# A change to a kernel

A Trainium2 kernel in raw Bass for eight cores. Each change is traced through the code before it is run; then its result is given, and at the end why.

## The inputs

From the reference program:

~~~python
kernel_name = 'mk_adj_seq_d4_adj_r2_3fea8d'
~~~

The reference program's inputs, by name, type and shape, before any split over the cores:

~~~text
x: float32 [8, 1024, 256]
adj: int32 [8, 1024, 1024]
L0_gnn_ln1_g: float32 [256]
L0_gnn_ln1_b: float32 [256]
L0_gnn_ln2_g: float32 [256]
L0_gnn_ln2_b: float32 [256]
L0_gnn_wq: float32 [256, 256]
L0_gnn_bq: float32 [256]
L0_gnn_wk: float32 [256, 256]
L0_gnn_bk: float32 [256]
L0_gnn_wv: float32 [256, 256]
L0_gnn_bv: float32 [256]
L0_gnn_wo: float32 [256, 256]
L0_gnn_bo: float32 [256]
L0_gnn_w1: float32 [256, 1024]
L0_gnn_b1: float32 [1024]
L0_gnn_w2: float32 [1024, 256]
L0_gnn_b2: float32 [256]
L1_gnn_W: float32 [512, 256]
L1_gnn_b: float32 [256]
L1_gnn_gamma: float32 [256]
L1_gnn_beta: float32 [256]
L2_gnn_Wq: float32 [256, 256]
L2_gnn_Wk: float32 [256, 256]
L2_gnn_Wv: float32 [256, 256]
L2_gnn_Wo: float32 [256, 256]
L2_gnn_bo: float32 [256]
L2_gnn_gamma: float32 [256]
L2_gnn_beta: float32 [256]
L3_gnn_Wq: float32 [2, 128, 256]
L3_gnn_bq: float32 [2, 128]
L3_gnn_Wk: float32 [2, 128, 256]
L3_gnn_bk: float32 [2, 128]
L3_gnn_Wc: float32 [2, 256, 256]
L3_gnn_ln_g: float32 [2, 256]
L3_gnn_ln_b: float32 [2, 256]
~~~

## The kernel

This version passes the check below. Parts that the changes do not touch are left out, as marked.

~~~python
import concourse.bass as bass
from concourse import mybir
from contextlib import ExitStack
F32 = mybir.dt.float32
F32R = mybir.dt.float32r
I32 = mybir.dt.int32
ALU = mybir.AluOpType
ACT = mybir.ActivationFunctionType
P = 128
D = 256
DC = D // P
BIG = 1.0e30
# ... lines 13 to 43 left out
class FirstNorm:
    def __init__(self, nc, ctx, x, z, tiles):
# ... lines 46 to 49 left out
        self.stats_part, self.stats_done, self.c_part, self.c_done, self.z_done = (
            nc.alloc_semaphore(name=f"first_{n}") for n in ("stats_part", "stats_done", "c_part", "c_done", "z_done"))
# ... lines 52 to 71 left out
class AttentionWeights:
    def __init__(self, nc, ctx, tag, wq, wk, wv, wo, bq, bk, bo, gamma, beta, score_scale, preload=None):
        def sb(name, shape, dt=F32):
            return ctx.enter_context(nc.sbuf_tensor(f"{tag}_{name}", shape, dt))
# ... lines 76 to 79 left out
        self.raw = preload.w_fold if preload else [sb(f"w_raw{i}", [P, DC, w.shape[1]]) for i, w in enumerate(self.sources)]
        QW = D if self.folded else P
        self.wq, self.wv = ([sb(f"{n}_{part}", [P, DC, w], F32R) for part in ("hi", "lo")] for n, w in (("wq", QW), ("wv", D)))
# ... lines 83 to 89 left out
        self.w_in, self.w_ps, self.w_part = (nc.alloc_semaphore(name=f"{tag}_{n}") for n in ("w_in", "w_ps", "w_part"))
# ... lines 91 to 94 left out
        for raw, w in [] if self.preload else zip(self.raw, self.sources):
# ... lines 96 to 131 left out
def attention_layers(nc, consts, x_in, x_other, out, stored, mask, xT, weights, N):
    T = N // P
    HALF = 512
    L = len(weights)
    RING = 3
    QC = [DC if w.folded else 1 for w in weights]
    order = []
# ... lines 139 to 142 left out
    order[0] = order[0][TURNED_BEFORE // 2:]
# ... lines 144 to 149 left out
    with nc.cleanup_on_exit(), ExitStack() as ctx:
        def sb(name, shape, dt=F32):
            return ctx.enter_context(nc.sbuf_tensor(f"att_{name}", shape, dt))
        def pb(name, shape):
            return ctx.enter_context(nc.psum_tensor(f"att_{name}", shape, F32))
        def sem(name):
            return nc.alloc_semaphore(name=f"att_{name}")
        ident, small = consts
# ... lines 158 to 160 left out
        kT = [(xT_hi, xT_lo) if w.folded else k_own for w in weights]
        v_hi, v_lo = sb("v_hi", [P, T, DV], F32R), sb("v_lo", [P, T, DV], F32R)
        score = [sb(f"score{j}", [P, N]) for j in range(2)]
        prob = [sb(f"prob{j}", [P, T, P]) for j in range(2)]
# ... lines 165 to 171 left out
        ps_s = [pb(f"ps_s{j}", [P, N]) for j in range(2)]
        ps_t = pb("ps_t", [P, N])
        ps_o = pb("ps_o", [P, HALF])
        ps_p = pb("ps_p", [P, HALF])
        ring = [ps_p[:], ps_t[:, 0:HALF], ps_t[:, HALF:2 * HALF]]
# ... lines 177 to 198 left out
        def _(pool):
            def p_low(g):
                pool.wait_ge(prob_high, 2 * g + 2)
                for k in (2, 3):
                    part = slice(k * T // 4, (k + 1) * T // 4)
# ... lines 204 to 239 left out
        def _(act):
            def high(l, i):
                kind, n, w = order[l][i], base[l] + i, weights[l]
# ... lines 243 to 285 left out
        def _(pe):
            def three(out, l_hi, l_lo, r_hi, r_lo, n, last):
                pe.matmul(out, l_hi, r_hi, start=(n == 0), stop=False)
                pe.matmul(out, l_hi, r_lo, start=False, stop=False)
                return pe.matmul(out, l_lo, r_hi, start=False, stop=(n == last))
            def fill(l, i):
                kind, n, w, j = order[l][i], base[l] + i, weights[l], order[l][i][1]
# ... lines 293 to 338 left out
            def turn(g):
# ... lines 340 to 348 left out
            def weigh(g):
                if g == 0:
                    pe.wait_ge(ones_made, 3)
                else:
                    pe.wait_ge(out_read, g)
                for k in range(T):
                    if k == 0:
                        pe.wait_ge(prob_low_1, g + 1)
                    elif k == T // 2 or k == 3 * T // 4:
                        pe.wait_ge(prob_low_2, 2 * g + 4 * k // T - 1)
                    mm = three(ps_o[:, 0:DV], prob_hi[g % 2][:, k, :], prob_lo[g % 2][:, k, :], v_hi[:, k, :], v_lo[:, k, :],
                               k, T - 1)
                mm.then_inc(out_full, 1)
# ... lines 362 to 378 left out
        def _(dve):
# ... lines 380 to 383 left out
            def low(l, i):
                kind, n, w = order[l][i], base[l] + i, weights[l]
# ... lines 386 to 481 left out
def direction_layer(nc, tag, consts, nextT, x_tok, x_new, adj, mask, adjT, w_parts, bias, gamma, beta, N):
    T = N // P
    XB, YB = T // 2, T
    NP = XB + YB
    RING = 4
    HALF = 512
    NEXT = TURNED_BEFORE // 2
    with nc.cleanup_on_exit(), ExitStack() as ctx:
        def sb(name, shape, dt=F32):
            return ctx.enter_context(nc.sbuf_tensor(f"{tag}_{name}", shape, dt))
        def pb(name, shape):
            return ctx.enter_context(nc.psum_tensor(f"{tag}_{name}", shape, F32))
        def sem(name):
            return nc.alloc_semaphore(name=f"{tag}_{name}")
        w_hi, w_lo = w_parts
        bias_row, gamma_row, beta_row = sb("bias_row", [P, D]), sb("gamma_row", [P, D]), sb("beta_row", [P, D])
        ident, small = consts
# ... lines 499 to 508 left out
        ring = [pb(f"ring{i}", [P, HALF]) for i in range(RING)]
        ps_o = [pb(f"ps_o{i}", [P, 2, HALF]) for i in range(2)]
# ... lines 511 to 561 left out
        def _(act):
            def high(n):
# ... lines 564 to 590 left out
        def _(pe):
            def three(out, l_hi, l_lo, r_hi, r_lo, n, last):
                pe.matmul(out, l_hi, r_hi, start=(n == 0), stop=False)
                pe.matmul(out, l_hi, r_lo, start=False, stop=False)
                return pe.matmul(out, l_lo, r_hi, start=False, stop=(n == last))
            def turn(n, src, i):
# ... lines 597 to 620 left out
            for n in range(NP):
                if n >= RING:
                    pe.wait_ge(proj_lo, n - RING + 1)
# ... lines 624 to 639 left out
        def _(dve):
# ... lines 641 to 645 left out
            def low(n):
# ... lines 647 to 658 left out
            def finish(t):
                j = t % 2
                dve.wait_ge(out_full, t + 1)
                dve.tensor_scalar(cnt[:], ps_o[j][:, :, D:D + 1], TINY, None, ALU.add).then_inc(fin_part, 1)
# ... lines 663 to 665 left out
                dve.scalar_tensor_tensor(mean1[:], ps_o[j][:, 0, 0:D], inv[:, 0, :], bias_row[:], ALU.mult, ALU.add).then_inc(fin_part, 1)
                dve.wait_ge(fin_part, 5 * t + 3)
                dve.scalar_tensor_tensor(mean12[:], ps_o[j][:, 1, 0:D], inv[:, 1, :], mean1[:], ALU.mult, ALU.add).then_inc(fin_part, 1)
# ... lines 669 to 671 left out
                dve.scalar_tensor_tensor(y[:], mean12[:], 0.0, x_tok[:, t, :], ALU.max, ALU.add).then_inc(out_read, 1)
# ... lines 673 to 691 left out
            low(NP + NEXT - 1)
            dve.wait_ge(fin_part, 5 * T + 1)
            dve.wait_ge(rstd_part, 3 * T - 1)
            dve.scalar_tensor_tensor(x_new[:, T - 1, :], y[:], ln_c[:, 1:2], beta_row[:], ALU.mult, ALU.add).then_inc(new_done, 1)
# ... lines 696 to 706 stand in the diff
            return ctx.enter_context(nc.sbuf_tensor(f"{tag}_{name}", shape, dt))
        self.N = N
# ... lines 709 to 711 left out
        self.adj_in = [nc.alloc_semaphore(name=f"{tag}_adj_in{j}") for j in range(2)]
        self.mask_made, self.edge_made, self.bias_made = (
            nc.alloc_semaphore(name=f"{tag}_{n}") for n in ("mask_made", "edge_made", "bias_made"))
# ... lines 715 to 719 left out
    def make_edges(self, act, g, part):
# ... lines 721 to 723 left out
        half = slice(part * self.N // 2, (part + 1) * self.N // 2)
        act.activation(self.edges[g % 2][:, half], self.bias[g % 2][:, half].bitcast(I32), ACT.Square, scale=EDGE ** 0.5)\
           .then_inc(self.edge_made, 1)
# ... lines 727 to 739 stand in the diff
    RING = 7
# ... lines 741 to 748 stand in the diff
            return ctx.enter_context(nc.sbuf_tensor(f"{tag}_{name}", shape, dt))
        def sem(name):
            return nc.alloc_semaphore(name=f"{tag}_{name}")
# ... lines 752 to 761 left out
        bv_row, v_bias = sb("bv_row", [P, D]), sb("v_bias", [P, D])
        ident, small = consts
# ... lines 764 to 766 left out
        ring = [ctx.enter_context(nc.psum_tensor(f"{tag}_ring{i}", [P, HALF], F32)) for i in range(RING)]
        ps_c = ctx.enter_context(nc.psum_tensor(f"{tag}_ps_c", [P, HALF], F32))
        names = ("vec_in bv_in ready vec_turned col_made gain_made wide_made shift_qk shift_v by_dim_made sum_made ordered qk_bias_made v_bias_made "
                 "w_scaled w_high w_split full high low stat_part stats_done rstd_part rstd_done z_done")
        (vec_in, bv_in, ready, vec_turned, col_made, gain_made, wide_made, shift_qk, shift_v, by_dim_made, sum_made, ordered, qk_bias_made, v_bias_made,
         w_scaled, w_high, w_split, full, high, low, stat_part, stats_done, rstd_part, rstd_done, z_done) = (sem(n) for n in names.split())
        x_loaded = [sem(f"x_loaded{j}") for j in range(XQ)]
        w_in = [sem(f"w_in{i}") for i in range(3)]
        x_t = x_in[0].rearrange("(t p) d -> p t d", p=P)
        block = ctx.enter_context(nc.Block())
        def in_heads(w):
            return w[:].rearrange("p c (m r d) -> p (c m) r d", m=DC, r=GROUP)
        def by_head(w, i):
            return in_heads(w) if i == 2 else w[:].rearrange("p c (m d r) -> p (c m) r d", m=DC, r=GROUP)
        @block.sync
        def _(sp):
# ... lines 783 to 799 stand in the diff
            for k, value in enumerate((-0.5, -1.0, EPS)):
                pool.memset(small[:, k:k + 1], value).then_inc(ready, 1)
            pool.wait_ge(ready, 4)
            pool.affine_select(out=ident[:], in_=ident[:], compare_op=ALU.not_equal, fill=1.0,
                               base=0, pattern=[[-1, P]], channel_multiplier=1).then_inc(ready, 1)
            for j in range(2):
                half = slice(j * HT, (j + 1) * HT)
                e = [small[:, k:k + 1].to_broadcast([P, HT]) for k in range(3)]
                pool.wait_ge(stats_done, (j + 1) * HT)
                pool.tensor_tensor(ln_c[:, 0, half], mean_var[:, half, 1], e[2], ALU.add).then_inc(rstd_part, 1)
# ... lines 810 to 818 left out
        def _(act):
            for i, vector in enumerate((g1, b1, bq, bk)):
                act.dma_start(vec_rows[:, i, :], vector.rearrange("(c p) -> c p", p=P)).then_inc(vec_in, 16)
            def normalise(j):
                act.wait_ge(rstd_done, j + 1)
                for t in range(j * HT, (j + 1) * HT):
# ... lines 825 to 833 stand in the diff
                    act.activation(zT_hi[:, :, ts], ring[n % RING][:].rearrange("p (c n) -> p c n", c=DC), ACT.Identity).then_inc(high, 1)
# ... lines 835 to 845 stand in the diff
        def _(pe):
            def three(out, l_hi, l_lo, r_hi, r_lo, n, last):
                pe.matmul(out, l_hi, r_hi, start=(n == 0), stop=False)
                pe.matmul(out, l_hi, r_lo, start=False, stop=False)
                return pe.matmul(out, l_lo, r_hi, start=False, stop=(n == last))
            def shift_columns(i):
                pe.wait_ge(col_made, 1)
                pe.wait_ge(w_in[i], 16)
                for m in range(DC):
                    for c in range(DC):
                        mm = pe.matmul(ps_c[:, 8 + i * DC + m:9 + i * DC + m],
                                       w_raw[i][:, c, m * P:(m + 1) * P], col[:, 1, c:c + 1], start=(c == 0), stop=(c == DC - 1))
# ... lines 858 to 864 stand in the diff
            for i in range(4):
                mm = pe.transpose(ps_c[:, i * DC:(i + 1) * DC], vec_rows[:, i, :], ident[0:DC, 0:DC])
            mm.then_inc(vec_turned, 1)
            for n, tile in enumerate(SEQ):
                kind = tile[0]
                ps = ring[n % RING]
                if n >= RING:
                    pe.wait_ge(low, n - RING + 1)
# ... lines 873 to 878 left out
                elif kind == "V":
                    if tile[1] == 0:
                        pe.wait_ge(w_split, 3)
                        pe.wait_ge(wide_made, DC)
                        pe.wait_ge(qk_bias_made, 2)
                        for c in range(DC):
                            mm = pe.matmul(ps_c[:, D:2 * D], shift_wide[:, c, :], w_raw[2][:, c, :], start=(c == 0), stop=(c == DC - 1))
                        mm.then_inc(shift_v, 1)
                    for r in range(2):
                        t = 2 * tile[1] + r
                        ts = slice(t * P, (t + 1) * P)
                        for c in range(DC):
                            mm = three(ps[:, r * D:(r + 1) * D], zT_hi[:, c, ts], zT_lo[:, c, ts], w_hi[2][:, c, :],
                                       w_lo[2][:, c, :], c, DC - 1)
# ... lines 893 to 910 stand in the diff
                tiles = range(j * HT, (j + 1) * HT)
                for t in tiles:
# ... lines 913 to 918 left out
            def high_weights(i):
                dve.wait_ge(w_in[i], 16)
# ... lines 921 to 936 stand in the diff
            statistics(0)
            dve.wait_ge(vec_turned, 1)
            dve.tensor_copy(col[:], ps_c[:, 0:4 * DC].rearrange("p (i c) -> p i c", i=4)).then_inc(col_made, 1)
            statistics(1)
            dve.wait_ge(col_made, 1)
            dve.tensor_scalar(q_gain[:], col[:, 0, :], SCALE, None, ALU.mult).then_inc(gain_made, 1)
# ... lines 943 to 987 stand in the diff
    NG = H // GROUP
    STEPS = T * H
    LAST = STEPS - 1
    with nc.cleanup_on_exit(), ExitStack() as ctx:
        def sb(name, shape, dt=F32):
            return ctx.enter_context(nc.sbuf_tensor(f"{tag}_{name}", shape, dt))
        def pb(name, shape):
            return ctx.enter_context(nc.psum_tensor(f"{tag}_{name}", shape, F32))
        def sem(name):
            return nc.alloc_semaphore(name=f"{tag}_{name}")
        wo_raw, wo_hi, wo_lo = sb("wo_raw", [P, DC, D]), sb("wo_hi", [P, DC, D], F32R), sb("wo_lo", [P, DC, D], F32R)
        bo_row = sb("bo_row", [P, D])
        ident = consts[0]
        score = [sb(f"score{i}", [P, N]) for i in range(3)]
        row_min = [sb(f"row_min{i}", [P, 1]) for i in range(3)]
        prob = [sb(f"prob{i}", [P, N]) for i in range(2)]
        sums = [sb(f"sums{j}", [P, H]) for j in range(3)]
        probT = [sb(f"probT{m}", [P, GROUP, T, P]) for m in range(2)]
        outT = sb("outT", [P, NG, P])
# ... lines 1007 to 1015 stand in the diff
         group_out, raw_done, raw_turned, inv_done, att_done, attT_full, attT_high, attT_low, wo_full, x_done, res_ready) = (sem(n) for n in names.split())
# ... lines 1017 to 1037 stand in the diff
            pool.wait_ge(w_part, 1)
            pool.tensor_tensor(wo_lo[:], wo_raw[:], wo_hi[:].bitcast(F32), ALU.subtract).then_inc(w_split, 1)
            for g in range(3, T):
# ... lines 1041 to 1043 left out
        def _(act):
            def exps(n):
# ... lines 1046 to 1048 left out
                g, h = divmod(n, H)
                act.activation(prob[n % 2][:], score[n % 3][:], ACT.Exp, bias=row_min[n % 3][:], scale=-1.0,
                               accum_out=sums[g % 3][:, h:h + 1]).then_inc(exp_done, 1)
# ... lines 1052 to 1064 stand in the diff
                g, h = divmod(n, H)
                if n < LAST:
# ... lines 1067 to 1075 stand in the diff
                    first_norm.normalise(act, h - H // 2)
            att_high(T - 2)
            raw_out(T - 1)
            att_high(T - 1)
        @block.tensor
        def _(pe):
            def three(out, l_hi, l_lo, r_hi, r_lo, n, last):
                pe.matmul(out, l_hi, r_hi, start=(n == 0), stop=False)
                pe.matmul(out, l_hi, r_lo, start=False, stop=False)
# ... lines 1085 to 1136 stand in the diff
            for n in range(STEPS):
                g, h = divmod(n, H)
# ... lines 1139 to 1158 stand in the diff
        @block.vector
        def _(dve):
            def take(n):
                g, h = divmod(n, H)
# ... lines 1163 to 1166 left out
                    dve.wait_ge(exp_done, n - 2)
                dve.tensor_tensor_reduce(score[n % 3][:], ps_s[n % 2][:], bias.bias[g % 2][:], 1.0, 3.0e38, ALU.add, ALU.min,
                                         row_min[n % 3][:]).then_inc(taken, 1)
# ... lines 1170 to 1205 stand in the diff
                    first_norm.statistics(dve, h - H // 2)
                if g == T - 1 and h == 0:
                    first_norm.aggregate(dve)
            att_low(T - 2)
            add_residual(T - 2)
            average(T - 1)
# ... lines 1212 to 1215 left out
def mlp_layer(nc, tag, consts, x_tok, x_out, preload, following, w_dir_parts, N):
    HALF = 512
    CT = HALF // P
    NC = N // HALF
    with nc.cleanup_on_exit(), ExitStack() as ctx:
        def sb(name, shape, dt=F32):
            return ctx.enter_context(nc.sbuf_tensor(f"{tag}_{name}", shape, dt))
        def pb(name, shape):
            return ctx.enter_context(nc.psum_tensor(f"{tag}_{name}", shape, F32))
        def sem(name):
            return nc.alloc_semaphore(name=f"{tag}_{name}")
        ident, small = consts
# ... lines 1228 to 1230 left out
        x_c, x_new = ([x[:, c * CT:(c + 1) * CT, :] for c in range(NC)] for x in (x_tok, x_out))
# ... lines 1232 to 1239 left out
        ps_o = [pb(f"ps_o{i}", [P, HALF]) for i in range(2)]
# ... lines 1241 to 1243 left out
        (w_part, w1_high, w_split, w2_high, w2_split, z_full, zT_made, zT_high, zT_low, h_full, h_gelu, h_high, h_low_d, h_low_p,
         stat_part, stats_done, rstd_part, rstd_done, z_done, res_done, out_full, x_done) = (sem(n) for n in names.split())
# ... lines 1246 to 1250 left out
        def _(pool):
            half, minus, eps = (small[:, k:k + 1].to_broadcast([P, CT]) for k in range(3))
            def norm_consts(c):
                pool.wait_ge(stats_done, c * CT)
                pool.tensor_tensor(ln_c[:, 0, :], mean_var[:, :, 1], eps, ALU.add).then_inc(rstd_part, 1)
# ... lines 1256 to 1261 left out
            def residual(c):
                if c > 0:
                    pool.wait_ge(z_done, CT * c)
                pool.tensor_tensor(x_c[c], x_c[c], b2_row[:].unsqueeze(1).to_broadcast([P, CT, D]), ALU.add).then_inc(res_done, 1)
            pool.wait_ge(w1_high, 1)
            pool.tensor_tensor(w1_lo[:], w1_raw, w1_hi[:].bitcast(F32), ALU.subtract).then_inc(w_split, 1)
# ... lines 1268 to 1277 left out
        def _(act):
# ... lines 1279 to 1284 left out
            act.activation(w1_hi[:], w1_raw, ACT.Identity).then_inc(w1_high, 1)
            split_high(0)
            act.activation(w2_hi[:], w2_raw, ACT.Identity).then_inc(w2_high, 1)
# ... lines 1288 to 1301 left out
        def _(pe):
            def three(out, l_hi, l_lo, r_hi, r_lo, n, last):
                pe.matmul(out, l_hi, r_hi, start=(n == 0), stop=False)
                pe.matmul(out, l_hi, r_lo, start=False, stop=False)
                return pe.matmul(out, l_lo, r_hi, start=False, stop=(n == last))
            def turn(c):
# ... lines 1308 to 1316 left out
            pe.wait_ge(w_split, 1)
            for c in range(NC):
# ... lines 1319 to 1329 left out
                for t in range(CT):
# ... lines 1331 to 1333 left out
                    if n >= 2:
                        pe.wait_ge(x_done, n - 1)
# ... lines 1336 to 1342 left out
        def _(dve):
# ... lines 1344 to 1365 left out
            for c in range(NC):
                last = c == NC - 1
# ... lines 1368 to 1383 left out
                for t in range(CT):
# ... lines 1385 to 1387 left out
                    dve.tensor_tensor(x_new[c][:, t, :], ps_o[t % 2][:, 0:D], x_c[c][:, t, :], ALU.add).then_inc(x_done, 1)
def graph_net(nc, x, adj, adj_turned, ln1_g, ln1_b, ln2_g, ln2_b, wq0, bq0, wk0, bk0, wv0, bv0, wo0, bo0, w1, b1, w2, b2,
              w_dir, b_dir, gamma1, beta1, wq2, wk2, wv2, wo2, bo2, gamma2, beta2, wq3, bq3, wk3, bk3, wc3, gamma3, beta3,
              out):
    B, N, _ = x.shape
    out_stored = nc.alloc_semaphore(name="out_stored")
    T = N // P
    L, _, F = wq3.shape
    with ExitStack() as tokens:
        x_a, x_b = (tokens.enter_context(nc.sbuf_tensor(f"x_{n}", [P, T, D], F32)) for n in "ab")
        consts = [tokens.enter_context(nc.sbuf_tensor(n, [P, w], F32)) for n, w in (("ident", P), ("small", 3))]
        preload = Preload(nc, tokens, N, w1, w2, (wq2, wk2, wv2, wo2), w_dir, ln2_g, ln2_b, b1, b2)
        with ExitStack() as heads:
            qT, kT = (preload.parts(i, N) for i in range(2))
# ... lines 1402 to 1408 stand in the diff
            heads_attend(nc, "heads", consts, x_a, x_b, qT, kT, q_stack, k_stack, qk_in, v, bias, preload, first_norm, wo0, bo0, N)
        fold = AttentionWeights(nc, tokens, "fold_w", wq2, wk2, wv2, wo2, None, None, bo2, gamma2, beta2, float(D) ** -0.5, preload)
        w_dir_parts = [tokens.enter_context(nc.sbuf_tensor(f"w_dir_{part}", [P, 2, DC, D], F32R)) for part in ("hi", "lo")]
        mlp_layer(nc, "mlp", consts, x_b, x_a, preload, fold, w_dir_parts, N)
        xT = [tokens.enter_context(nc.sbuf_tensor(f"xT_{part}", [P, DC, N], F32R)) for part in ("hi", "lo")]
        direction_layer(nc, "dir", consts, xT, x_a, x_b, adj, preload.mask, adj_turned, w_dir_parts, b_dir, gamma1, beta1, N)
        last = [AttentionWeights(nc, tokens, f"att{k}_w", wq3[k], wk3[k], wc3[k], None, bq3[k], bk3[k], None, gamma3[k],
# ... lines 1416 to 1425 left out
        args.append(nc.dram_tensor(name, list(shape), dtype, kind="ExternalInput").ap())
    args.append(nc.dram_tensor("out", list(shapes["x"][0]), F32, kind="ExternalOutput").ap())
    graph_net(nc, *args)
def kernel(**inputs):
# ... lines 1430 to 1433 left out
    B, N, _ = adj.shape
# ... lines 1435 to 1445 left out
    done = run_bass_kernel_spmd(nc, cores, core_ids=list(range(B)))
    return np.concatenate([r["out"] for r in done.results], axis=0)
~~~

## The check

Each version is built for the chip and then run in the instruction-level simulator with its race detector on. The run must end, and the outputs must be finite and agree with the reference within bounds. A version can fail by a data race, a semaphore race, a deadlock, NaN or inf, wrong values, a read of memory that it has not written, or a refusal by the build. The simulator fills memory that was never written with NaN and refuses most reads of bytes that still belong to an earlier tile.

## Change 1, to the kernel above

~~~diff
--- before.py
+++ after.py
@@ -696,11 +696,10 @@
 H = 8
 HD = D // H
 GROUP = P // HD
-EARLY_PAIRS = 2
+EARLY_TILES = 2
 EDGE = 0.1
 Q_PARTS, K_PARTS = (0, 0, 1), (0, 1, 0)
 PARTS = len(Q_PARTS)
-ORDER = [r + c * GROUP for r in range(GROUP) for c in range(DC)]
 class HeadsBias:
     def __init__(self, nc, ctx, tag, adj, N):
         def sb(name, shape, dt=F32):
@@ -727,13 +726,10 @@
     def make_bias(self, pool, g):
         pool.wait_ge(self.mask_made, g + 1)
         pool.tensor_tensor(self.bias[g % 2][:], self.bias[g % 2][:], self.edges[g % 2][:], ALU.subtract).then_inc(self.bias_made, 1)
-def stack_pair(sp, stack, parts, order, qk_in, r):
+def stack_chunk(sp, stack, parts, order, landed, c, cols):
+    heads = slice(c * GROUP, (c + 1) * GROUP)
     for j, part in enumerate(order):
-        sp.dma_start(stack[:].bitcast(F32)[j::PARTS, r:H:GROUP, :], parts[part].bitcast(F32)[r::GROUP, :, :]).then_inc(qk_in[r], 16)
-def stack_queries(sp, q_stack, qT, qk_in, r):
-    stack_pair(sp, q_stack, qT, Q_PARTS, qk_in, r)
-def stack_keys(sp, k_stack, kT, qk_in, r):
-    stack_pair(sp, k_stack, kT, K_PARTS, qk_in, r)
+        sp.dma_start(stack[:].bitcast(F32)[j::PARTS, heads, cols], parts[part].bitcast(F32)[:, c, cols]).then_inc(landed, 16)
 def heads_project(nc, tag, consts, x_in, x_tok, qT, kT, q_stack, k_stack, qk_in, v, bias, g1, b1, wq, bq, wk, bk, wv, bv, N):
     T = N // P
     HALF = 512
@@ -741,8 +737,8 @@
     SCALE = -float(HD) ** -0.5
     HT = T // 2
     XQ = 4
-    SEQ = [("X", 0), ("X", 1), ("Q", 0, 0), ("Q", 1, 0), ("X", 2), ("X", 3), ("K", 0, 0), ("K", 1, 0),
-           ("Q", 0, 1), ("Q", 1, 1), ("K", 0, 1), ("K", 1, 1), ("V", 0), ("V", 1), ("V", 2), ("V", 3)]
+    SEQ = [("X", 0), ("X", 1), ("K", 0, 0), ("Q", 0, 0), ("X", 2), ("X", 3), ("K", 0, 1), ("K", 1, 0), ("K", 1, 1), ("Q", 1, 0),
+           ("V", 0), ("V", 1), ("V", 2), ("V", 3), ("Q", 0, 1), ("Q", 1, 1)]
     AT = {tile: n for n, tile in enumerate(SEQ)}
     with nc.cleanup_on_exit(), ExitStack() as ctx:
         def sb(name, shape, dt=F32):
@@ -783,17 +779,16 @@
             for j in range(XQ):
                 part = slice(j * T // XQ, (j + 1) * T // XQ)
                 sp.dma_start(x_tok[:, part, :], x_t[:, part, :]).then_inc(x_loaded[j], 16)
-            for i, w in enumerate((wq, wk, wv)):
+            for i, w in ((1, wk), (0, wq), (2, wv)):
                 sp.dma_start(w_raw[i][:], w.rearrange("(c p) n -> p c n", p=P)).then_inc(w_in[i], 16)
             sp.dma_start(bv_row[:], bv.partition_broadcast(P)).then_inc(bv_in, 16)
             for g in range(2):
                 bias.load(sp, g)
-            sp.wait_ge(low, AT["Q", 1, 1] + 1)
-            for r in range(EARLY_PAIRS):
-                stack_queries(sp, q_stack, qT, qk_in, r)
-            sp.wait_ge(low, AT["K", 1, 1] + 1)
-            for r in range(EARLY_PAIRS):
-                stack_keys(sp, k_stack, kT, qk_in, r)
+            for c in range(DC):
+                sp.wait_ge(low, AT["K", c, 1] + 1)
+                stack_chunk(sp, k_stack, kT, K_PARTS, qk_in[c], c, slice(0, N))
+                sp.wait_ge(low, max(AT["K", c, 1], AT["Q", c, 0]) + 1)
+                stack_chunk(sp, q_stack, qT, Q_PARTS, qk_in[c], c, slice(0, EARLY_TILES * P))
         @block.gpsimd
         def _(pool):
             pool.memset(ident[:], 0.0).then_inc(ready, 1)
@@ -825,9 +820,11 @@
                     act.activation(z[:, t, :], x_tok[:, t, :], ACT.Identity, bias=ln_c[:, 2, t:t + 1],
                                    scale=ln_c[:, 1, t:t + 1]).then_inc(z_done, 1)
             normalise(0)
-            for n, tile in enumerate(SEQ[:AT["V", 0]]):
-                if tile == ("Q", 0, 0):
+            for n, tile in enumerate(SEQ):
+                if tile == ("K", 0, 0):
                     normalise(1)
+                if tile[0] == "V":
+                    continue
                 act.wait_ge(full, n + 1)
                 if tile[0] == "X":
                     ts = slice(2 * tile[1] * P, (2 * tile[1] + 2) * P)
@@ -835,11 +832,11 @@
                 else:
                     kind, m, k = tile
                     if k == 0 and m == 0:
-                        act.wait_ge(qk_bias_made, 1 if kind == "Q" else 2)
+                        act.wait_ge(qk_bias_made, 1 if kind == "K" else 2)
                     s = slice(k * HALF, (k + 1) * HALF)
                     act.activation((qT, kT)[kind == "K"][0][:, m, s], ring[n % RING][:], ACT.Identity,
                                    bias=qk_bias[:, int(kind == "K"), m:m + 1]).then_inc(high, 1)
-                if tile in (("K", 1, 0), ("K", 1, 1)):
+                if tile in (("Q", 1, 0), ("Q", 1, 1)):
                     for part in range(2):
                         bias.make_edges(act, tile[2], part)
         @block.tensor
@@ -858,7 +855,7 @@
                 mm.then_inc(shift_qk, 1)
             def order_columns(i):
                 pe.wait_ge(by_dim_made, 1)
-                pe.wait_ge(sum_made, i + 1)
+                pe.wait_ge(sum_made, 2 - i)
                 pe.matmul(ps_c[:, 16 + i * DC:16 + (i + 1) * DC], by_dim[:], qk_sum[:, i, :], start=True, stop=True).then_inc(ordered, 1)
             pe.wait_ge(ready, 5)
             pe.wait_ge(vec_in, 16 * 4)
@@ -893,18 +890,20 @@
                 else:
                     which, m, k = int(kind == "K"), tile[1], tile[2]
                     if m == 0 and k == 0:
-                        if which == 0:
-                            shift_columns(0)
-                        order_columns(which)
-                        pe.wait_ge(w_split, which + 1)
+                        if which == 1:
+                            shift_columns(1)
+                            order_columns(1)
+                        pe.wait_ge(w_split, 2 - which)
                     pe.wait_ge(low, AT["X", 2 * k + 1] + 1)
                     ws, ts = slice(m * P, (m + 1) * P), slice(k * HALF, (k + 1) * HALF)
                     for c in range(DC):
                         mm = three(ps[:], w_hi[which][:, c, ws], w_lo[which][:, c, ws], zT_hi[:, c, ts], zT_lo[:, c, ts], c, DC - 1)
                 mm.then_inc(full, 1)
-                if tile == ("Q", 1, 0):
+                if tile == ("K", 0, 0):
                     pe.wait_ge(qk_bias_made, 1)
-                    shift_columns(1)
+                    shift_columns(0)
+                if tile == ("Q", 0, 0):
+                    order_columns(0)
         @block.vector
         def _(dve):
             def statistics(j):
@@ -921,16 +920,16 @@
                 for c in range(DC):
                     dve.tensor_scalar(w_gain[i][:, c, :], w_raw[i][:, c, :], q_gain[:, c:c + 1] if i == 0 else col[:, 0, c:c + 1],
                                       None, ALU.mult).then_inc(w_scaled, 1)
-                dve.wait_ge(w_scaled, DC * (i + 1))
+                dve.wait_ge(w_scaled, DC * (1, 0, 2)[i] + DC)
                 dve.tensor_copy(by_head(w_hi[i], i), in_heads(w_gain[i])).then_inc(w_high, 1)
             def low_weights(i):
-                dve.wait_ge(w_high, i + 1)
+                dve.wait_ge(w_high, (1, 0, 2)[i] + 1)
                 dve.tensor_tensor(by_head(w_lo[i], i), in_heads(w_gain[i]), by_head(w_hi[i], i).bitcast(F32), ALU.subtract).then_inc(w_split, 1)
             def sum_columns(i):
-                dve.wait_ge(shift_qk, i + 1)
+                dve.wait_ge(shift_qk, 2 - i)
                 dve.tensor_tensor(qk_sum[:, i, :], ps_c[:, 8 + i * DC:8 + (i + 1) * DC], col[:, 2 + i, :], ALU.add).then_inc(sum_made, 1)
             def bias_columns(i):
-                dve.wait_ge(ordered, i + 1)
+                dve.wait_ge(ordered, 2 - i)
                 dve.tensor_scalar(qk_bias[:, i, :], ps_c[:, 16 + i * DC:16 + (i + 1) * DC], (SCALE, 1.0)[i], None, ALU.mult).then_inc(qk_bias_made, 1)
             dve.wait_ge(ready, 5)
             dve.tensor_copy(by_dim[:].rearrange("p (d r) -> p r d", r=GROUP), ident[:].rearrange("p (r d) -> p r d", r=GROUP)).then_inc(by_dim_made, 1)
@@ -943,45 +942,49 @@
             for c in range(DC):
                 dve.tensor_copy(shift_wide[:, c, :], col[:, 1, c:c + 1].to_broadcast([P, P])).then_inc(wide_made, 1)
             dve.wait_ge(gain_made, 1)
-            high_weights(0)
-            low_weights(0)
-            for n, tile in enumerate(SEQ[:AT["V", 0]]):
+            high_weights(1)
+            low_weights(1)
+            for n, tile in enumerate(SEQ):
+                if tile == ("K", 0, 0):
+                    sum_columns(1)
+                    high_weights(0)
+                    bias_columns(1)
+                    low_weights(0)
                 if tile == ("Q", 0, 0):
                     sum_columns(0)
-                    high_weights(1)
                     bias_columns(0)
-                    low_weights(1)
                 if tile == ("X", 2):
-                    sum_columns(1)
-                if tile == ("K", 0, 0):
-                    bias_columns(1)
                     high_weights(2)
+                if tile == ("K", 0, 1):
                     low_weights(2)
-                dve.wait_ge(high, n + 1)
+                if tile == ("V", 0):
+                    dve.wait_ge(bv_in, 16)
+                    dve.wait_ge(shift_v, 1)
+                    dve.tensor_tensor(v_bias[:], ps_c[:, D:2 * D], bv_row[:], ALU.add).then_inc(v_bias_made, 1)
+                    dve.wait_ge(v_bias_made, 1)
+                if tile[0] == "V":
+                    dve.wait_ge(full, n + 1)
+                else:
+                    dve.wait_ge(high, n + 1 - sum(done[0] == "V" for done in SEQ[:n]))
                 if tile[0] == "X":
                     ts = slice(2 * tile[1] * P, (2 * tile[1] + 2) * P)
                     dve.tensor_tensor(zT_lo[:, :, ts], ring[n % RING][:].rearrange("p (c n) -> p c n", c=DC),
                                       zT_hi[:, :, ts].bitcast(F32), ALU.subtract).then_inc(low, 1)
+                elif tile[0] == "V":
+                    k = tile[1]
+                    dve.tensor_tensor(v[:, 2 * k:2 * k + 2, :, :], ring[n % RING][:].rearrange("p (t h d) -> p t h d", t=2, h=H),
+                                      v_bias[:].rearrange("p (h d) -> p h d", h=H).unsqueeze(1).to_broadcast([P, 2, H, HD]),
+                                      ALU.add).then_inc(low, 1)
                 else:
                     kind, m, k = tile
                     s = slice(k * HALF, (k + 1) * HALF)
                     hi, lo = (qT, kT)[kind == "K"]
                     if m == 0 and k == 0:
-                        dve.wait_ge(qk_bias_made, 1 if kind == "Q" else 2)
+                        dve.wait_ge(qk_bias_made, 1 if kind == "K" else 2)
                     dve.scalar_tensor_tensor(lo[:, m, s], ring[n % RING][:], qk_bias[:, int(kind == "K"), m:m + 1],
                                              hi[:, m, s].bitcast(F32), ALU.add, ALU.subtract).then_inc(low, 1)
-                if tile in (("K", 1, 0), ("K", 1, 1)):
+                if tile in (("Q", 1, 0), ("Q", 1, 1)):
                     bias.make_mask(dve, tile[2])
-            dve.wait_ge(bv_in, 16)
-            dve.wait_ge(shift_v, 1)
-            dve.tensor_tensor(v_bias[:], ps_c[:, D:2 * D], bv_row[:], ALU.add).then_inc(v_bias_made, 1)
-            dve.wait_ge(v_bias_made, 1)
-            for k in range(T // 2):
-                n = AT["V", k]
-                dve.wait_ge(full, n + 1)
-                dve.tensor_tensor(v[:, 2 * k:2 * k + 2, :, :], ring[n % RING][:].rearrange("p (t h d) -> p t h d", t=2, h=H),
-                                  v_bias[:].rearrange("p (h d) -> p h d", h=H).unsqueeze(1).to_broadcast([P, 2, H, HD]),
-                                  ALU.add).then_inc(low, 1)
 def heads_attend(nc, tag, consts, x_res, x_new, qT, kT, q_stack, k_stack, qk_in, v, bias, preload, first_norm, wo, bo, N):
     T = N // P
     HALF = 512
@@ -1007,9 +1010,17 @@
         inv, att = sb("inv", [P, H, 1]), sb("att", [P, H, HD])
         attT_hi, attT_lo = sb("attT_hi", [P, DC, P], F32R), sb("attT_lo", [P, DC, P], F32R)
         ps_s = [pb(f"ps_s{j}", [P, N]) for j in range(2)]
-        ps_t = pb("ps_t", [P, N])
+        ps_t = [pb(f"ps_t{i}", [P, HALF]) for i in range(3)]
         ps_o = pb("ps_o", [P, 2, NG, P])
-        ps_w = pb("ps_w", [P, HALF])
+        slots = []
+        for n in range(STEPS):
+            g, h = divmod(n, H)
+            slots += [("turn", n, 0), ("turn", n, 1)]
+            slots += [("raw", g - 1)] * (g > 0 and h == 5) + [("out", g - 2)] * (g > 1 and h == 1) + [("att", g - 1)] * (g > 0 and h == 7)
+        slots += [("out", T - 2), ("raw", T - 1), ("att", T - 1), ("out", T - 1)]
+        slot_at = {use: i for i, use in enumerate(slots)}
+        def bank(*use):
+            return ps_t[slot_at[use] % len(ps_t)]
         names = ("w_in w_part w_split score_full taken exp_done turned evac_a evac_d "
                  "group_out raw_done raw_turned inv_done att_done attT_full attT_high attT_low wo_full x_done res_ready")
         (w_in, w_part, w_split, score_full, taken, exp_done, turned, evac_a, evac_d,
@@ -1017,21 +1028,19 @@
         block = ctx.enter_context(nc.Block())
         @block.sync
         def _(sp):
-            for r in range(EARLY_PAIRS, GROUP):
-                stack_queries(sp, q_stack, qT, qk_in, r)
-                stack_keys(sp, k_stack, kT, qk_in, r)
-            for i, h in enumerate(ORDER):
-                sp.dma_start(wo_raw[i % GROUP * HD:(i % GROUP + 1) * HD, i // GROUP, :], wo[h * HD:(h + 1) * HD, :]).then_inc(w_in, 16)
+            for c in range(DC):
+                stack_chunk(sp, q_stack, qT, Q_PARTS, qk_in[DC], c, slice(EARLY_TILES * P, N))
+            sp.dma_start(wo_raw[:], wo.rearrange("(c p) n -> p c n", p=P)).then_inc(w_in, 16)
             sp.dma_start(bo_row[:], bo.partition_broadcast(P)).then_inc(w_in, 16)
             for g in range(2, T):
                 sp.wait_ge(taken, (g - 1) * H)
                 bias.load(sp, g)
-            for r4 in range(GROUP):
-                sp.wait_ge(qk_in[r4], 16 * 2 * PARTS)
+            for landed in qk_in:
+                sp.wait_ge(landed, 16 * 2 * PARTS)
             preload.load(sp)
         @block.gpsimd
         def _(pool):
-            pool.wait_ge(w_in, 16 * (H + 1))
+            pool.wait_ge(w_in, 16 * 2)
             pool.tensor_tensor(x_res[:], x_res[:], bo_row[:].unsqueeze(1).to_broadcast([P, T, D]), ALU.add).then_inc(res_ready, 1)
             bias.make_bias(pool, 2)
             pool.tensor_copy(wo_hi[:], wo_raw[:]).then_inc(w_part, 1)
@@ -1052,13 +1061,13 @@
             def evacuate(n):
                 act.wait_ge(turned, 2 * n + 1)
                 act.activation(probT[n // GROUP % 2][:, n % GROUP, 0:T // 2, :],
-                               ps_t[:, 0:HALF].rearrange("p (t n) -> p t n", n=P), ACT.Copy).then_inc(evac_a, 1)
+                               bank("turn", n, 0)[:].rearrange("p (t n) -> p t n", n=P), ACT.Copy).then_inc(evac_a, 1)
             def raw_out(g):
                 act.wait_ge(group_out, g + 1)
                 act.activation(outT[:], ps_o[:, g % 2, :, :], ACT.Copy).then_inc(raw_done, 1)
             def att_high(g):
                 act.wait_ge(attT_full, g + 1)
-                act.activation(attT_hi[:], ps_w[:, D:2 * D].rearrange("p (c n) -> p c n", c=DC), ACT.Identity)\
+                act.activation(attT_hi[:], bank("att", g)[:, 0:D].rearrange("p (c n) -> p c n", c=DC), ACT.Identity)\
                    .then_inc(attT_high, 1)
             exps(0)
             for n in range(STEPS):
@@ -1067,9 +1076,9 @@
                     exps(n + 1)
                 if g > 0 and h == 4:
                     raw_out(g - 1)
-                evacuate(n)
                 if g > 1 and h == 0:
                     att_high(g - 2)
+                evacuate(n)
                 if h in (1, 2) and 1 <= g < T - 1:
                     bias.make_edges(act, g + 1, h - 1)
                 if g == T - 1 and h >= H // 2 and h - H // 2 < first_norm.tiles:
@@ -1085,52 +1094,67 @@
                 return pe.matmul(out, l_lo, r_hi, start=False, stop=(n == last))
             def scores(n):
                 g, h = divmod(n, H)
-                if g == 0 and h % 2 == 0:
-                    pe.wait_ge(qk_in[h // 2], 16 * 2 * PARTS)
+                if g == 0 and h % GROUP == 0:
+                    pe.wait_ge(qk_in[h // GROUP], 16 * 2 * PARTS)
+                if g == EARLY_TILES and h == 0:
+                    pe.wait_ge(qk_in[DC], 16 * 2 * PARTS)
                 if n >= 2:
                     pe.wait_ge(taken, n - 1)
                 for k in range(2):
-                    mm = pe.matmul(ps_s[n % 2][:, k * HALF:(k + 1) * HALF], q_stack[:, ORDER[h], g * P:(g + 1) * P],
-                                   k_stack[:, ORDER[h], k * HALF:(k + 1) * HALF], start=True, stop=True)
+                    mm = pe.matmul(ps_s[n % 2][:, k * HALF:(k + 1) * HALF], q_stack[:, h, g * P:(g + 1) * P],
+                                   k_stack[:, h, k * HALF:(k + 1) * HALF], start=True, stop=True)
                 mm.then_inc(score_full, 1)
+            def wait_free(*use):
+                i = slot_at[use]
+                if i < len(ps_t):
+                    return
+                last = slots[i - len(ps_t)]
+                if last[0] == "turn":
+                    pe.wait_ge((evac_a, evac_d)[last[2]], last[1] + 1)
+                elif last[0] == "raw":
+                    pe.wait_ge(att_done, last[1] + 1)
+                elif last[0] == "att":
+                    pe.wait_ge(attT_low, last[1] + 1)
+                else:
+                    pe.wait_ge(x_done, last[1] + 1)
             def turn(n):
                 pe.wait_ge(exp_done, n + 1)
                 for k in range(2):
-                    if n > 0:
-                        pe.wait_ge((evac_a, evac_d)[k], n)
-                    for c in range(k * T // 2, (k + 1) * T // 2):
-                        mm = pe.transpose(ps_t[:, c * P:(c + 1) * P], prob[n % 2][:, c * P:(c + 1) * P], ident[:])
+                    wait_free("turn", n, k)
+                    for c in range(T // 2):
+                        at = k * HALF + c * P
+                        mm = pe.transpose(bank("turn", n, k)[:, c * P:(c + 1) * P], prob[n % 2][:, at:at + P], ident[:])
                     mm.then_inc(turned, 1)
-            def weigh(m, part):
+            def weigh(m):
                 g, hg = divmod(m, NG)
-                if part == 0:
-                    if hg == 0 and g >= 1:
-                        pe.wait_ge(raw_done, g)
-                    pe.wait_ge(evac_a, GROUP * (m + 1))
-                    pe.wait_ge(evac_d, GROUP * (m + 1))
-                for c in range(part * T // GROUP, (part + 1) * T // GROUP):
+                if hg == 0 and g >= 1:
+                    pe.wait_ge(raw_done, g)
+                pe.wait_ge(evac_a, GROUP * (m + 1))
+                pe.wait_ge(evac_d, GROUP * (m + 1))
+                for c in range(T):
                     for r in range(GROUP):
-                        mm = pe.matmul(ps_o[HD * r:HD * r + HD, g % 2, hg, :], v[:, c, ORDER[hg * GROUP + r], :],
+                        mm = pe.matmul(ps_o[HD * r:HD * r + HD, g % 2, hg, :], v[:, c, hg * GROUP + r, :],
                                        probT[m % 2][:, r, c, :], start=(c == 0), stop=(c == T - 1))
-                if hg == NG - 1 and part == GROUP - 1:
+                if hg == NG - 1:
                     mm.then_inc(group_out, 1)
             def turn_raw(g):
                 pe.wait_ge(raw_done, g + 1)
-                if g > 0:
-                    pe.wait_ge(x_done, g)
+                wait_free("raw", g)
                 for c in range(DC):
-                    mm = pe.transpose(ps_w[:, c * P:(c + 1) * P], outT[:, c, :], ident[:])
+                    mm = pe.transpose(bank("raw", g)[:, c * P:(c + 1) * P], outT[:, c, :], ident[:])
                 mm.then_inc(raw_turned, 1)
             def turn_att(g):
                 pe.wait_ge(att_done, g + 1)
+                wait_free("att", g)
                 for c in range(DC):
-                    mm = pe.transpose(ps_w[:, D + c * P:D + (c + 1) * P],
+                    mm = pe.transpose(bank("att", g)[:, c * P:(c + 1) * P],
                                       att[:].rearrange("p h d -> p (h d)")[:, c * P:(c + 1) * P], ident[:])
                 mm.then_inc(attT_full, 1)
             def project(g):
                 pe.wait_ge(attT_low, g + 1)
+                wait_free("out", g)
                 for c in range(DC):
-                    mm = three(ps_w[:, 0:D], attT_hi[:, c, :], attT_lo[:, c, :], wo_hi[:, c, :], wo_lo[:, c, :], c, DC - 1)
+                    mm = three(bank("out", g)[:, 0:D], attT_hi[:, c, :], attT_lo[:, c, :], wo_hi[:, c, :], wo_lo[:, c, :], c, DC - 1)
                 mm.then_inc(wo_full, 1)
             scores(0)
             scores(1)
@@ -1139,20 +1163,18 @@
                 if n + 2 < STEPS:
                     scores(n + 2)
                 turn(n)
-                if n >= GROUP:
-                    weigh(n // GROUP - 1, n % GROUP)
                 if g > 0 and h == 5:
                     turn_raw(g - 1)
-                if g > 0 and h == 7:
-                    turn_att(g - 1)
                 if g > 1 and h == 1:
                     if g == 2:
                         pe.wait_ge(w_split, 1)
                     project(g - 2)
-            for part in range(GROUP):
-                weigh(STEPS // GROUP - 1, part)
-                if part == 1:
-                    project(T - 2)
+                if n >= GROUP and n % GROUP == GROUP - 1:
+                    weigh(n // GROUP - 1)
+                if g > 0 and h == 7:
+                    turn_att(g - 1)
+            project(T - 2)
+            weigh(STEPS // GROUP - 1)
             turn_raw(T - 1)
             turn_att(T - 1)
             project(T - 1)
@@ -1170,36 +1192,36 @@
             def evacuate(n):
                 dve.wait_ge(turned, 2 * n + 2)
                 dve.tensor_copy(probT[n // GROUP % 2][:, n % GROUP, T // 2:T, :],
-                                ps_t[:, HALF:2 * HALF].rearrange("p (t n) -> p t n", n=P)).then_inc(evac_d, 1)
+                                bank("turn", n, 1)[:].rearrange("p (t n) -> p t n", n=P)).then_inc(evac_d, 1)
             def average(g):
                 dve.wait_ge(exp_done, (g + 1) * H)
                 dve.reciprocal(inv[:, :, 0], sums[g % 3][:]).then_inc(inv_done, 1)
                 dve.wait_ge(inv_done, g + 1)
                 dve.wait_ge(raw_turned, g + 1)
-                dve.tensor_tensor(att[:], ps_w[:, 0:D].rearrange("p (h d) -> p h d", h=H),
+                dve.tensor_tensor(att[:], bank("raw", g)[:, 0:D].rearrange("p (h d) -> p h d", h=H),
                                   inv[:].to_broadcast([P, H, HD]), ALU.mult).then_inc(att_done, 1)
             def att_low(g):
                 dve.wait_ge(attT_high, g + 1)
-                dve.tensor_tensor(attT_lo[:], ps_w[:, D:2 * D].rearrange("p (c n) -> p c n", c=DC),
+                dve.tensor_tensor(attT_lo[:], bank("att", g)[:, 0:D].rearrange("p (c n) -> p c n", c=DC),
                                   attT_hi[:].bitcast(F32), ALU.subtract).then_inc(attT_low, 1)
             def add_residual(g):
                 dve.wait_ge(wo_full, g + 1)
                 dve.wait_ge(res_ready, 1)
-                dve.tensor_tensor(x_new[:, g, :], ps_w[:, 0:D], x_res[:, g, :], ALU.add).then_inc(x_done, 1)
+                dve.tensor_tensor(x_new[:, g, :], bank("out", g)[:, 0:D], x_res[:, g, :], ALU.add).then_inc(x_done, 1)
             take(0)
             take(1)
             for n in range(STEPS):
                 g, h = divmod(n, H)
                 if n + 2 < STEPS:
                     take(n + 2)
-                evacuate(n)
-                if g > 0 and h == 6:
-                    average(g - 1)
                 if g > 1 and h == 0:
                     att_low(g - 2)
-                if g > 1 and h == 2:
+                evacuate(n)
+                if g > 0 and h == 5:
+                    average(g - 1)
+                if g > 1 and h == 1:
                     add_residual(g - 2)
-                if h == 3 and 1 <= g < T - 1:
+                if h == 2 and 1 <= g < T - 1:
                     bias.make_mask(dve, g + 1)
                 if g == T - 2 and h >= H // 2 and h - H // 2 < first_norm.tiles:
                     dve.wait_ge(x_done, h - H // 2 + 1)
@@ -1402,7 +1424,7 @@
             q_stack = heads.enter_context(nc.sbuf_tensor("q_stack", [PARTS * HD, H, N], F32R))
             k_stack = heads.enter_context(nc.sbuf_tensor("k_stack", [PARTS * HD, H, N], F32R))
             v = heads.enter_context(nc.sbuf_tensor("v_heads", [P, T, H, HD], F32))
-            qk_in = [nc.alloc_semaphore(name=f"qk_in{r}") for r in range(GROUP)]
+            qk_in = [nc.alloc_semaphore(name=f"qk_in{c}") for c in range(DC + 1)]
             bias = HeadsBias(nc, heads, "bias", adj, N)
             first_norm = FirstNorm(nc, heads, x_b, x_a, T // 2)
             heads_project(nc, "proj", consts, x, x_a, qT, kT, q_stack, k_stack, qk_in, v, bias, ln1_g, ln1_b, wq0, bq0, wk0, bk0, wv0, bv0, N)
~~~

### Trace

**1. Hunks in order.**
- Constants: `EARLY_TILES = 2`; `ORDER` is gone.
- `stack_chunk` replaces the pair helpers: DMAs into `q_stack`/`k_stack`, counted on `landed`.
- `SEQ` is reordered: K first, V before the second Q half.
- SP of `heads_project`: weight load order, `low` waits, stack DMAs on `qk_in[c]`.
- ACT, PE and DVE of `heads_project`: K before Q in counts on `qk_bias_made`, `sum_made`, `shift_qk`, `ordered`, `w_split`, `w_scaled`, `w_high`; V folded into the DVE loop.
- `heads_attend`: `ps_t` becomes three banks with a `slots` rotation; `ps_w` is gone.
- `heads_attend` also has a single `wo_raw` DMA, natural head order, whole `weigh`, and moved consumers.
- `qk_in` now has DC+1 = 3 semaphores.

**2. Names and sizes.** N = 1024 and T = 8 (two 512 halves, four V tiles); H = 8, HD = 32, GROUP = 4, DC = NG = 2, STEPS = 64. PSUM in attend: `ps_s` 2×2 banks, `ps_t` 3, `ps_o` 2·2·128·4 = 2048 B, 1. That is 8, which fits. No printed line still uses `ORDER`, `EARLY_PAIRS` or `ps_w`.

**3. The stacking DMA.** Destination `stack[...][j::PARTS, heads, cols]` is [32, 4, cols]; source `parts[part]...[:, c, cols]` is [128, cols]. `by_head` lays columns as `(m d r)`, so source partition is d·4+r, and the destination walks d, then r, then column. Element orders agree, and head = c·4+r. Is the differing dim split legal? The Trainium skill's DMA page picks the engine count from each side's own slowest dim and reports copies with the two sides split differently. Neither side steps partitions in a later dim, so its mis-addressing rule does not apply. Whether the builder insists on equal shapes is not printed; a small doubt remains.

**4. Stack waits.** Indices: X0 0, X1 1, K00 2, Q00 3, X2 4, X3 5, K01 6, K10 7, K11 8, Q10 9, V 10–13, Q01 14, Q11 15. `low` rises once per tile in this order. For c=0, SP waits 7 (K00 and K01 done, Q00 done). For c=1 it waits 9, then 10 (Q10). Early columns 0:256 lie in half 0. Each `qk_in[c]` receives 3+3 DMAs, 96; `qk_in[DC]` receives 2·3, 96. All waits ask 16·2·3 = 96, the full count.

**5. Late queries.** Columns 256:1024 are sent from attend's SP with no wait on `low`, which SP last saw at 10, while Q01 and Q11 land at 15 and 16. What orders them? Only the end of the `heads_project` block and `cleanup_on_exit`. In the passing version attend's PE starts writing `ps_s` after waiting only on `qk_in`, whose DMAs follow K,1,1. The last V tiles were then still to be read by DVE from ring banks in the same eight-bank PSUM. That could pass the race detector only if the boundary joins the engines, so it also covers ACT/DVE writes before this SP DMA.

**6. `heads_project` counts.** `shift_columns(1)` gives `shift_qk` 1, and `sum_columns(1)` waits 2−1 = 1. `order_columns(1)` waits `sum_made` 1; `bias_columns(1)` waits `ordered` 1 and yields `qk_bias_made` 1. For i=0 every count is 2. `w_scaled` waits are 2, 4, 6 for i = 1, 0, 2; `w_high` waits 1, 2, 3; `w_split` waits are K 1, Q 2, V 3.

**7. Cycle at K00/Q00?** DVE at n=2 runs `sum_columns(1)`, `high_weights(0)`, `bias_columns(1)`, `low_weights(0)`, then waits `high` 3. PE meanwhile does `shift_columns(1)`, `order_columns(1)`, K00, waits `qk_bias_made` 1, `shift_columns(0)`, waits `w_split` 2, Q00, `order_columns(0)`. `w_split` 2 comes before DVE waits for `high` 3, and ACT needs only K00 and `qk_bias_made` 1. `sum_columns(0)` then needs `shift_qk` 2, already issued. ACT's Q00 waits 2, fed by `ordered` 2. `normalise(1)` precedes ACT's K00 wait, so X2 is fed. No cycle.

**8. `ps_c` and the rings.** One bank is shared by PE and DVE. PE writes follow `col_made`, `sum_made` 1, `qk_bias_made` 1, `sum_made` 2 and `qk_bias_made` 2 in turn, each posted by the DVE read before it. Accumulations there are sequential, so `start` clearing the bank loses no open sum. Rings: tile 14 uses ring 0, last used by tile 7, and waits `low` 8.

**9. V in the loop.** DVE waits `full` n+1 for V. For Q01 `high` must be 15−4 = 11, and ACT skips V, so Q01 is its eleventh. `low_weights(2)` is at n=6, before V0 needs `w_split` 3.

**10. Slot order against PE order.** Per step: both turns, raw at h=5, out at h=1, att at h=7. PE issues the same; `weigh` takes no slot. Tail: out 6, raw 7, att 7, out 7, also the PE tail. Starting trips: slot 3 = turn(1,1) waits `evac_a` 1.

**11. Middle trips.** raw 0 is slot 28, behind slot 25, turn(12,1): `evac_d` 13. turn(15,0), slot 31, waits `att_done` 1; DVE runs `average(0)` after `evacuate(13)`. att 0 is slot 33 behind turn(14,1). turn(17,0), slot 36, waits `attT_low` 1; ACT and DVE take att 0 at n=16 before `evacuate(16)`. out 0, slot 38, waits `evac_d` 17. turn(19,0), slot 41, waits `x_done` 1, given by `add_residual(0)` at n=17. In the tail out 6 waits `evac_a` 64, raw 7 `evac_d` 64, att 7 `attT_low` 7, out 7 `x_done` 7. Lines 1212–1215, the last consumers, are left out.

**12. Bank readers.** Does each release cover every reader? att has ACT then DVE, and `att_low` waits `attT_high`, so `attT_low` covers both. The other uses have one reader.

**13. `weigh`.** `weigh(1)` at n=11 posts `group_out` 1; `raw_out(0)` at n=12; `weigh(2)` at n=15 waits `raw_done` 1, so PE never writes `ps_o` during that read. `probT` reuse: `weigh(m-2)` is issued at step 4m−1, before turn(4m), whose `turned` releases evacuation; the Trainium skill's TensorE page has matmuls complete in program order. The four r groups lie in separate quadrants, so their `start` flags do not clear each other.

**14. Other reuse.** `outT`, `att`, `attT_hi`: the writer's wait (`group_out`, `raw_turned`, `attT_full`) follows, on PE, the previous reader. `make_mask` at h=2 sits beside ACT's second `make_edges` at h=2, which depends on no later DVE work; the bodies' inner waits are left out. `w_in` is 16·2 for two DMAs, both waited in full. `wo` rows c·128+r·32 match natural heads in `outT`, `v`, and `sums`.

**15. Weighing.** No fault found. The riskiest new access is the late query DMA of step 5, closed by the block boundary; the shape split of step 3 is the other doubt. The forecast is a pass.

Verdict before the run: it passes the check (chance of passing: 83 in 100).

### Result

The version passed the check.

## Why change 1 passed

A near version deadlocked:

~~~text
DeadlockException: Deadlock detected!
simulate(): machine quiescent with 31 timeline(s) still parked — deadlock:
  core 0 I-105: parked on SemWait { wait: SyncWait { sync_type: semaphore, id: 107, ant_name: Some("bias_mask_made"), wait_mode: sem_ge_imm, wait_value: Some(1), wait_reg: None }, receive_overhead_ns: 35 }
  core 0 I-133: parked on SemWait { wait: SyncWait { sync_type: semaphore, id: 127, ant_name: Some("proj_qk_bias_made"), wait_mode: sem_ge_imm, wait_value: Some(2), wait_reg: None }, receive_overhead_ns: 8 }
[cut]
~~~

From that version to this one:

~~~diff
--- before.py
+++ after.py
@@ -953,4 +953,5 @@
                 if tile == ("Q", 0, 0):
                     sum_columns(0)
+                    bias_columns(0)
                 if tile == ("X", 2):
                     high_weights(2)
@@ -980,6 +981,4 @@
                     hi, lo = (qT, kT)[kind == "K"]
                     if m == 0 and k == 0:
-                        if kind == "Q":
-                            bias_columns(0)
                         dve.wait_ge(qk_bias_made, 1 if kind == "K" else 2)
                     dve.scalar_tensor_tensor(lo[:, m, s], ring[n % RING][:], qk_bias[:, int(kind == "K"), m:m + 1],
~~~

The riskiest place is the knot between DVE and ACT at tile `("Q", 0, 0)`. ACT runs `act.wait_ge(qk_bias_made, 1 if kind == "K" else 2)` before the activation that raises `high` to 4. DVE alone makes the second `qk_bias_made`, in `bias_columns(0)`. In the passing version that call stands directly after `sum_columns(0)`, before `dve.wait_ge(high, n + 1 - ...)`, which asks 4 at n = 3. `sum_columns(0)` needs `shift_qk` 2 and `bias_columns(0)` needs `ordered` 2. PE posts both without needing `high` 4, so ACT gets its 2.

The near version calls `bias_columns(0)` after that wait: DVE waits for ACT's `high` 4 while ACT waits for DVE's `qk_bias_made` 2. The message agrees: I-133 is parked on `proj_qk_bias_made` at 2, likely ACT. I-105, on `bias_mask_made` at 1, is likely Pool in `make_bias`, starved because DVE reaches `make_mask` only at `("Q", 1, 0)`. The engine of each id is not printed.

The deciding rule comes from the code: each engine's stream stops at its wait, so an increment must precede any wait that depends on it. The message confirms it.

On a chip. No chip run of this version is shown, and a pass in the simulator leaves that open.

The trace in hindsight. Step 7 decided it: it traced the K00/Q00 exchange and found no cycle, with "ACT's Q00 waits 2, fed by `ordered` 2". It did not quote the line that matters most, `bias_columns(0)` standing ahead of DVE's wait for `high` 4, though its conclusion holds.

The slot numbers of steps 10 and 11 recount correctly, as do the `low` waits 7, 9 and 10 and the `high` wait 11.

Step 5 rested on a guess about the block boundary, whose joining code is not printed; the pass settles that nothing was reported there. Step 3's doubt about the split shapes is settled for build and simulator. Steps 11 and 14 name lines that are left out. No second fault was named.

To carry over. When tiles are reordered across engines that hand counts both ways, check at each tile that an engine posts the count its partner needs before it waits for that partner's result.
